# Layer-0 attention: weighting of the last keys as one block-diagonal matmul per head group, with extra TensorE keep-busy matmuls

A Trainium2 kernel in raw Bass, reviewed for correctness before it was run.

## The reference

~~~python
import numpy as np
import jax
import jax.numpy as jnp
def _softmax(x, axis=-1):
    return jax.nn.softmax(x, axis=axis)
def _gelu(x):
    return jax.nn.gelu(x, approximate=True)
def _silu(x):
    return jax.nn.silu(x)
def _sigmoid(x):
    return jax.nn.sigmoid(x)
def _layernorm(x, axis=-1, eps=1e-05):
    m = jnp.mean(x, axis=axis, keepdims=True)
    v = jnp.var(x, axis=axis, keepdims=True)
    return (x - m) / jnp.sqrt(v + eps)
def _scatter_add(tgt, idx, src, axis=0):
    return tgt.at[idx].add(src)
def _segment_sum(src, seg, n):
    return jax.ops.segment_sum(src, seg, n)
kernel_name = 'mk_xattn_seq_d2_seqx_r8_a01c1d'
def setup_inputs(seed: int=0):
    np.random.seed(seed)
    _w = jnp.asarray
    def _rec_inputs():
        import jax
        import jax.numpy as jnp
        _rk = jax.random.key(seed)
        x = -0.0001661 + 0.9999 * jax.random.normal(jax.random.fold_in(_rk, 1), (2, 512, 128), jnp.float32)
        _lenS = 512 - jax.random.randint(jax.random.fold_in(_rk, 7), (2,), 0, max(1, 512 // 4) + 1, jnp.int32)
        _lenS2 = 154 - jax.random.randint(jax.random.fold_in(_rk, 8), (2,), 0, max(1, 154 // 4) + 1, jnp.int32)
        _ctx_768P = jax.random.normal(jax.random.fold_in(_rk, 11), (2, 16, 96), jnp.float32)
        _ctx_768c = jax.random.dirichlet(jax.random.fold_in(_rk, 511), 0.3 * jnp.ones((16,), jnp.float32), (2, 154))
        _ctx_768t = jnp.einsum('bsk,bkd->bsd', _ctx_768c, _ctx_768P)
        _ctx_768t = _ctx_768t * jax.lax.rsqrt(jnp.mean(jnp.square(_ctx_768t)) + 1e-12) * 0.953939
        ctx_768 = 8.47981e-05 + 1.00068 * (_ctx_768t + 0.3 * jax.random.normal(jax.random.fold_in(_rk, 611), (2, 154, 96), jnp.float32))
        return (x, ctx_768)
    x, ctx_768 = _rec_inputs()
    def _L0_xattn_setup():
        import jax, jax.numpy as jnp
        import numpy as np
        LATENT = 128
        TEXT = 96
        HEADS = 16
        HEAD_DIM = LATENT // HEADS
        SCALE = HEAD_DIM ** (-0.5)
        LN_EPS = 1e-05
        key = jax.random.key(seed)
        ks = jax.random.split(key, 16)
        B, Tx, Txf = (4, 512, 32)
        def lin(k, fan_in, fan_out):
            bound = 1.0 / np.sqrt(fan_in)
            kw, kb = jax.random.split(k)
            W = jax.random.uniform(kw, (fan_in, fan_out), jnp.float32, -bound, bound)
            b = jax.random.uniform(kb, (fan_out,), jnp.float32, -bound, bound)
            return (W, b)
        Wq, bq = lin(ks[0], LATENT, LATENT)
        Wk, bk = lin(ks[1], TEXT, LATENT)
        Wv, bv = lin(ks[2], TEXT, LATENT)
        Wo, bo = lin(ks[3], LATENT, LATENT)
        W1, b1 = lin(ks[4], LATENT, 4 * LATENT)
        W2, b2 = lin(ks[5], 4 * LATENT, LATENT)
        return {'x': jax.random.normal(ks[6], (B, Tx, LATENT), jnp.float32), 'xf': jax.random.normal(ks[7], (B, Txf, TEXT), jnp.float32), 'Wq': Wq, 'bq': bq, 'Wk': Wk, 'bk': bk, 'Wv': Wv, 'bv': bv, 'Wo': Wo, 'bo': bo, 'ln_g': jnp.ones((LATENT,), jnp.float32), 'ln_b': jnp.zeros((LATENT,), jnp.float32), 'W1': W1, 'b1': b1, 'W2': W2, 'b2': b2}
    _L0_xattn_all = _L0_xattn_setup()
    _L0_xattn_in = {k: v for k, v in _L0_xattn_all.items() if k in ('Wq', 'bq', 'Wk', 'bk', 'Wv', 'bv', 'Wo', 'bo', 'ln_g', 'ln_b', 'W1', 'b1', 'W2', 'b2')}
    del _L0_xattn_all
    def _L1_xattn_setup():
        import jax, jax.numpy as jnp
        import numpy as np
        HEADS = 16
        D_HEAD = 64
        EPS = 1e-05
        def _ln(x, g, b):
            m = jnp.mean(x, axis=-1, keepdims=True)
            v = jnp.var(x, axis=-1, keepdims=True)
            return (x - m) * jax.lax.rsqrt(v + EPS) * g + b
        def _attn(xq, xc, Wq, Wk, Wv, Wo, bo):
            B, N, _ = xq.shape
            S = xc.shape[1]
            q = (xq @ Wq).reshape(B, N, HEADS, D_HEAD)
            k = (xc @ Wk).reshape(B, S, HEADS, D_HEAD)
            v = (xc @ Wv).reshape(B, S, HEADS, D_HEAD)
            scale = D_HEAD ** (-0.5)
            scores = jnp.einsum('bnhd,bshd->bhns', q, k) * scale
            attn = jax.nn.softmax(scores, axis=-1)
            out = jnp.einsum('bhns,bshd->bnhd', attn, v).reshape(B, N, HEADS * D_HEAD)
            return out @ Wo + bo
        def _geglu_ff(x, Wp, bp, Wf, bf):
            h = x @ Wp + bp
            a, gate = jnp.split(h, 2, axis=-1)
            return a * jax.nn.gelu(gate, approximate=False) @ Wf + bf
        key = jax.random.key(seed)
        ks = jax.random.split(key, 16)
        dim, ctx, inner, ffin = (128, 96, HEADS * D_HEAD, 4 * 128)
        def w(k, i, o):
            return jax.random.normal(k, (i, o), jnp.float32) * i ** (-0.5)
        inp = {'x': jax.random.normal(ks[0], (4, 256, dim), jnp.float32), 'context': jax.random.normal(ks[1], (4, 77, ctx), jnp.float32), 'Wq1': w(ks[2], dim, inner), 'Wk1': w(ks[3], dim, inner), 'Wv1': w(ks[4], dim, inner), 'Wo1': w(ks[5], inner, dim), 'bo1': jnp.zeros((dim,), jnp.float32), 'Wq2': w(ks[6], dim, inner), 'Wk2': w(ks[7], ctx, inner), 'Wv2': w(ks[8], ctx, inner), 'Wo2': w(ks[9], inner, dim), 'bo2': jnp.zeros((dim,), jnp.float32), 'Wp': w(ks[10], dim, 2 * ffin), 'bp': jnp.zeros((2 * ffin,), jnp.float32), 'Wf': w(ks[11], ffin, dim), 'bf': jnp.zeros((dim,), jnp.float32), 'g1': jnp.ones((dim,), jnp.float32), 'b1': jnp.zeros((dim,), jnp.float32), 'g2': jnp.ones((dim,), jnp.float32), 'b2': jnp.zeros((dim,), jnp.float32), 'g3': jnp.ones((dim,), jnp.float32), 'b3': jnp.zeros((dim,), jnp.float32)}
        return inp
    _L1_xattn_all = _L1_xattn_setup()
    _L1_xattn_in = {k: v for k, v in _L1_xattn_all.items() if k in ('Wq1', 'Wk1', 'Wv1', 'Wo1', 'bo1', 'Wq2', 'Wk2', 'Wv2', 'Wo2', 'bo2', 'Wp', 'bp', 'Wf', 'bf', 'g1', 'b1', 'g2', 'b2', 'g3', 'b3')}
    del _L1_xattn_all
    return {'x': x, 'ctx_768': ctx_768, 'L0_xattn_Wq': _L0_xattn_in['Wq'], 'L0_xattn_bq': _L0_xattn_in['bq'], 'L0_xattn_Wk': _L0_xattn_in['Wk'], 'L0_xattn_bk': _L0_xattn_in['bk'], 'L0_xattn_Wv': _L0_xattn_in['Wv'], 'L0_xattn_bv': _L0_xattn_in['bv'], 'L0_xattn_Wo': _L0_xattn_in['Wo'], 'L0_xattn_bo': _L0_xattn_in['bo'], 'L0_xattn_ln_g': _L0_xattn_in['ln_g'], 'L0_xattn_ln_b': _L0_xattn_in['ln_b'], 'L0_xattn_W1': _L0_xattn_in['W1'], 'L0_xattn_b1': _L0_xattn_in['b1'], 'L0_xattn_W2': _L0_xattn_in['W2'], 'L0_xattn_b2': _L0_xattn_in['b2'], 'L1_xattn_Wq1': _L1_xattn_in['Wq1'], 'L1_xattn_Wk1': _L1_xattn_in['Wk1'], 'L1_xattn_Wv1': _L1_xattn_in['Wv1'], 'L1_xattn_Wo1': _L1_xattn_in['Wo1'], 'L1_xattn_bo1': _L1_xattn_in['bo1'], 'L1_xattn_Wq2': _L1_xattn_in['Wq2'], 'L1_xattn_Wk2': _L1_xattn_in['Wk2'], 'L1_xattn_Wv2': _L1_xattn_in['Wv2'], 'L1_xattn_Wo2': _L1_xattn_in['Wo2'], 'L1_xattn_bo2': _L1_xattn_in['bo2'], 'L1_xattn_Wp': _L1_xattn_in['Wp'], 'L1_xattn_bp': _L1_xattn_in['bp'], 'L1_xattn_Wf': _L1_xattn_in['Wf'], 'L1_xattn_bf': _L1_xattn_in['bf'], 'L1_xattn_g1': _L1_xattn_in['g1'], 'L1_xattn_b1': _L1_xattn_in['b1'], 'L1_xattn_g2': _L1_xattn_in['g2'], 'L1_xattn_b2': _L1_xattn_in['b2'], 'L1_xattn_g3': _L1_xattn_in['g3'], 'L1_xattn_b3': _L1_xattn_in['b3']}
def reference(x, ctx_768, L0_xattn_Wq, L0_xattn_bq, L0_xattn_Wk, L0_xattn_bk, L0_xattn_Wv, L0_xattn_bv, L0_xattn_Wo, L0_xattn_bo, L0_xattn_ln_g, L0_xattn_ln_b, L0_xattn_W1, L0_xattn_b1, L0_xattn_W2, L0_xattn_b2, L1_xattn_Wq1, L1_xattn_Wk1, L1_xattn_Wv1, L1_xattn_Wo1, L1_xattn_bo1, L1_xattn_Wq2, L1_xattn_Wk2, L1_xattn_Wv2, L1_xattn_Wo2, L1_xattn_bo2, L1_xattn_Wp, L1_xattn_bp, L1_xattn_Wf, L1_xattn_bf, L1_xattn_g1, L1_xattn_b1, L1_xattn_g2, L1_xattn_b2, L1_xattn_g3, L1_xattn_b3):
    import jax
    import jax.numpy as jnp
    def _L0_xattn_ref(x, xf, Wq, bq, Wk, bk, Wv, bv, Wo, bo, ln_g, ln_b, W1, b1, W2, b2):
        import jax, jax.numpy as jnp
        import numpy as np
        LATENT = 128
        TEXT = 96
        HEADS = 16
        HEAD_DIM = LATENT // HEADS
        SCALE = HEAD_DIM ** (-0.5)
        LN_EPS = 1e-05
        B, Tx, D = x.shape
        Txf = xf.shape[1]
        q = (x @ Wq + bq).reshape(B, Tx, HEADS, HEAD_DIM).transpose(0, 2, 1, 3)
        k = (xf @ Wk + bk).reshape(B, Txf, HEADS, HEAD_DIM).transpose(0, 2, 1, 3)
        v = (xf @ Wv + bv).reshape(B, Txf, HEADS, HEAD_DIM).transpose(0, 2, 1, 3)
        scores = jnp.einsum('bhqd,bhkd->bhqk', q * SCALE, k)
        probs = jax.nn.softmax(scores, axis=-1)
        attn = jnp.einsum('bhqk,bhkd->bhqd', probs, v)
        out = attn.transpose(0, 2, 1, 3).reshape(B, Tx, D)
        out = out @ Wo + bo
        mu = jnp.mean(out, axis=-1, keepdims=True)
        var = jnp.var(out, axis=-1, keepdims=True)
        h = (out - mu) * jax.lax.rsqrt(var + LN_EPS) * ln_g + ln_b
        h = jax.nn.gelu(h @ W1 + b1, approximate=False)
        ffn = h @ W2 + b2
        out = out + ffn
        return x + out
    def _L1_xattn_ref(x, context, Wq1, Wk1, Wv1, Wo1, bo1, Wq2, Wk2, Wv2, Wo2, bo2, Wp, bp, Wf, bf, g1, b1, g2, b2, g3, b3):
        import jax, jax.numpy as jnp
        import numpy as np
        HEADS = 16
        D_HEAD = 64
        EPS = 1e-05
        def _ln(x, g, b):
            m = jnp.mean(x, axis=-1, keepdims=True)
            v = jnp.var(x, axis=-1, keepdims=True)
            return (x - m) * jax.lax.rsqrt(v + EPS) * g + b
        def _attn(xq, xc, Wq, Wk, Wv, Wo, bo):
            B, N, _ = xq.shape
            S = xc.shape[1]
            q = (xq @ Wq).reshape(B, N, HEADS, D_HEAD)
            k = (xc @ Wk).reshape(B, S, HEADS, D_HEAD)
            v = (xc @ Wv).reshape(B, S, HEADS, D_HEAD)
            scale = D_HEAD ** (-0.5)
            scores = jnp.einsum('bnhd,bshd->bhns', q, k) * scale
            attn = jax.nn.softmax(scores, axis=-1)
            out = jnp.einsum('bhns,bshd->bnhd', attn, v).reshape(B, N, HEADS * D_HEAD)
            return out @ Wo + bo
        def _geglu_ff(x, Wp, bp, Wf, bf):
            h = x @ Wp + bp
            a, gate = jnp.split(h, 2, axis=-1)
            return a * jax.nn.gelu(gate, approximate=False) @ Wf + bf
        x = _attn(_ln(x, g1, b1), _ln(x, g1, b1), Wq1, Wk1, Wv1, Wo1, bo1) + x
        x = _attn(_ln(x, g2, b2), context, Wq2, Wk2, Wv2, Wo2, bo2) + x
        x = _geglu_ff(_ln(x, g3, b3), Wp, bp, Wf, bf) + x
        return x
    x = _L0_xattn_ref(x, ctx_768, L0_xattn_Wq, L0_xattn_bq, L0_xattn_Wk, L0_xattn_bk, L0_xattn_Wv, L0_xattn_bv, L0_xattn_Wo, L0_xattn_bo, L0_xattn_ln_g, L0_xattn_ln_b, L0_xattn_W1, L0_xattn_b1, L0_xattn_W2, L0_xattn_b2)
    x = _L1_xattn_ref(x, ctx_768, L1_xattn_Wq1, L1_xattn_Wk1, L1_xattn_Wv1, L1_xattn_Wo1, L1_xattn_bo1, L1_xattn_Wq2, L1_xattn_Wk2, L1_xattn_Wv2, L1_xattn_Wo2, L1_xattn_bo2, L1_xattn_Wp, L1_xattn_bp, L1_xattn_Wf, L1_xattn_bf, L1_xattn_g1, L1_xattn_b1, L1_xattn_g2, L1_xattn_b2, L1_xattn_g3, L1_xattn_b3)
    return x
_drawn_inputs = setup_inputs
def setup_inputs(seed=0):
    import zlib
    import numpy as np
    out = dict(_drawn_inputs(seed))
    spreads = {'L0_xattn_ln_g': (1.0, 0.2),
     'L0_xattn_ln_b': (0.0, 0.338),
     'L1_xattn_bo1': (0.0, 0.1),
     'L1_xattn_bo2': (0.0, 0.1),
     'L1_xattn_bp': (0.0, 0.1),
     'L1_xattn_bf': (0.0, 0.1),
     'L1_xattn_g1': (1.0, 0.2),
     'L1_xattn_b1': (0.0, 0.1),
     'L1_xattn_g2': (1.0, 0.2),
     'L1_xattn_b2': (0.0, 0.348),
     'L1_xattn_g3': (1.0, 0.2),
     'L1_xattn_b3': (0.0, 0.1)}
    factors = {'L0_xattn_bq': 8.0, 'L0_xattn_bk': 8.0, 'L0_xattn_b1': 2.734}
    for name, (base, spread) in spreads.items():
        noise = np.random.default_rng([zlib.crc32(name.encode()), seed]).standard_normal(out[name].shape)
        drawn = base * np.exp(spread * noise) if base else spread * noise
        out[name] = jnp.asarray(drawn.astype(out[name].dtype))
    for name, factor in factors.items():
        out[name] = (out[name] * factor).astype(out[name].dtype)
    return out
~~~

## The kernel before

This version passed the check below.

Parts that the change does not touch are left out, as marked.

~~~python
import itertools
from contextlib import ExitStack
import concourse.bass as bass
from concourse import mybir
P = 128
D = 128
B = 2
N = 512
NT = B * N // P
TB = N // P
C = 96
S = 154
SC = S // 2
S1 = P
S2 = S - S1
H = 16
HD0 = D // H
HD = 64
INNER = H * HD
FF = 4 * D
EPS = 1e-5
NPAIR = B * H // 2
PAIRS = H // 2
NG = 2 * NPAIR
HN = N // 2
# ... lines 26 to 28 left out
ALU = mybir.AluOpType
ACT = mybir.ActivationFunctionType
AX = mybir.AxisListType.X
COL = dict(bq0=0, bk0=4, nq0=8, nk0=9, ln_g=10, ln_b=11, b1=12, g1=16, c1=17, g2=18, c2=19, g3=20, c3=21, bp=22, low=30, bv0=31)
NCOL = 32
ROW = dict(bo0=0, b20=1, bo1=2, bo2=3, bf=4)
def build(nc, a, out):
    ctx = ExitStack()
    with ctx:
        def sb(name, shape, dt=F32):
            return ctx.enter_context(nc.sbuf_tensor(name, shape, dt))
        def sem(name):
            return ctx.enter_context(nc.semaphore(name))
# ... lines 42 to 46 left out
        X = sb("X", [P, NT, D])
        O = sb("O", [P, NT, D])
        XC = sb("XC", [P, NT, D])
# ... lines 50 to 58 left out
        R = sb("R", [P, 3, 2, 2, N], F32R)
        PT = sb("PT", [P, 2, 8, N])
        V = sb("V", [P, NT, INNER])
        AT = sb("AT", [P, 8, B * N])
        psums = sb("psums", [P, 4, 2, N])
        maxw = sb("maxw", [P, 2, TB, P])
        mrows = sb("mrows", [P, 2, N], F32R)
        onesr = sb("onesr", [P, P], F32R)
        denw = sb("denw", [P, PAIRS // 2, 32])
        sel = sb("sel", [P, PAIRS, P], F32R)
        recw = sb("recw", [P, N], F32R)
        st6 = sb("st6", [P, TB, 6])
        mv = sb("mv", [P, TB, 2])
        rstd = sb("rstd", [P, TB, 1])
        work = sb("work", [P, 2, N])
        lnv = sb("lnv", [P, TB, 1])
        recs = work[:, 0, :]
        zeros = work[:, 0, 0:P]
        Rflat = R[:, :, :, :, :].rearrange("p a b c n -> p (a b c n)")
        Q0 = Rflat[:, 0:4 * B * N].rearrange("p (t n) -> p t n", t=4)
        K0 = Rflat[:, 4096:4096 + 4 * B * S].rearrange("p (t b k) -> p t b k", t=4, b=B)
        K0d = [v.rearrange("p (t k) -> p t k", t=4) for v in (Rflat[:, 5328:5328 + 4 * P], recw[:, :])]
        PT0 = PT[:, :, 0:5, :]
        selflat = psums[:, 0, :, :].rearrange("p h n -> p (h n)")
        wo0 = psums[:, 3, 1, 0:D]
        Vflat = V[:, :, :].rearrange("p t n -> p (t n)")
        V0all = Vflat[:, 0:1280]
        V0cells = V0all.rearrange("p (k u w) -> p k u w", u=4, w=16)
        wq0 = Vflat[:, 1600:2112].rearrange("p (t n) -> p t n", t=4)
        wk0 = Vflat[0:C, 2112:2624].rearrange("p (t n) -> p t n", t=4)
        wv0 = Vflat[0:C, 2624:2752]
        maxw0 = maxw[:, :, :, :].rearrange("p b t (a g f) -> p b t a g f", a=2, g=2)
        PT1 = PT[:, :, :, :].rearrange("p a (c h) n -> p a c h n", h=2)
        def whole0(n, half):
            k = n % 3
            at = 2752 + 2664 * half + 2 * N * k
            return Vflat[:, at:at + (2 * N if k < 2 else 4 * S)]
        ST = [ctx.enter_context(nc.psum_tensor(f"ST{i}", [P, 2, N], F32)) for i in range(2)]
        PV = ctx.enter_context(nc.psum_tensor("PV", [P, N], F32))
        DEN = ctx.enter_context(nc.psum_tensor("DEN", [P, N], F32))
        M = [ctx.enter_context(nc.psum_tensor(f"M{i}", [P, N], F32)) for i in range(2)]
        ld = {k: sem(f"ld_{k}") for k in ("xT0", "xT1", "wq0", "wk0", "ctxT", "wv0", "cols", "rows", "x", "ident", "wo0", "sel",
                                          "w1", "w2", "wq1", "wk1", "wv1", "wo1", "wq2", "wk2", "wv2", "wo2", "wp", "wf")}
        q0_done = sem("q0_done")
        full_done = sem("full_done")
        half_done = sem("half_done")
        split_done = [sem("split0_done"), sem("split1_done")]
        k0d_zero = sem("k0d_zero")
        k0d_done = sem("k0d_done")
        full_v = sem("full_v")
        v0_done = sem("v0_done")
        v0_ready = sem("v0_ready")
        v0_zero = sem("v0_zero")
        consts_set = sem("consts_set")
        maxw_zero = sem("maxw_zero")
        pad_zero = sem("pad_zero")
        warm_set = sem("warm_set")
        m_full = sem("m_full")
        m_free = sem("m_free")
        t_full = sem("t_full")
        mrow_set = sem("mrow_set")
        m0_full = sem("m0_full")
        m0_free = sem("m0_free")
        t0_full = sem("t0_full")
        less0 = sem("less0")
        st0_done = sem("st0_done")
        exp0_done = sem("exp0_done")
        pv0_done = sem("pv0_done")
        cp0_done = sem("cp0_done")
        tn0_full = sem("tn0_full")
        inv0_done = sem("inv0_done")
        mul0_done = sem("mul0_done")
        back0_full = sem("back0_full")
        norm0_done = sem("norm0_done")
        class Phase:
            def __init__(self, name, first, rows_of_chunk, chunks):
                self.first = first
                self.KC, self.NC = rows_of_chunk, chunks
                self.NK = rows_of_chunk * chunks
                self.units = chunks
                self.name = name
# ... lines 140 to 155 left out
        VALUES = {6: (0, TB), 7: (0, TB + 2), 9: (1, 0), 10: (1, 1), 12: (1, 2), 13: (1, 3)}
        SPREADS = {9: (None, 0), 10: (None, 1), 11: (2, 3), 18: (None, 0), 19: (1, 2), 20: (3, None),
# ... lines 158 to 187 left out
        ring, side, max_bank, turn0_bank = {}, {}, [], {}
        def bank(key):
            return ST[ring[key]]
        def half_bank(key):
            return M[side[key]][:, :] if key in side else ST[ring[key]][:, 0, :]
        def head(h):
            return slice(HD * h, HD * (h + 1))
        def split_parts(n):
            b, k = n // 3, n % 3
# ... lines 197 to 199 left out
        def proj0_bank(n, t):
            b, k = n // 3, n % 3
            if n < 2:
                return bank(("q0", n))[:, t % 2, :]
            pairs = (M[0], M[1]) if n in (2, 4) else (PV, DEN)
            return pairs[t % 2][:, :] if k < 2 else pairs[t // 2][:, (t % 2) * S:(t % 2 + 1) * S]
        half0_bank = (PV, DEN)
        scores0_bank = {}
        def scores0_count(n, u):
# ... lines 209 to 211 left out
        def second_bank(b):
            return DEN[:, :] if b == 0 else half_bank(("w2", b))
        def gated_bank(n):
            if n % 2 == 0:
                return M[0][:, :], M[1][:, :]
            if n == 3:
                return PV[:, :], DEN[:, :]
            return bank(("wp", n))[:, 0, :], bank(("wp", n))[:, 1, :]
        def rows_of(b, half=None):
            return (TB * b, TB) if half is None else (TB * b + TB // 2 * half, TB // 2)
        def queries_of(half):
            return slice(N + HN * half, N + HN * (half + 1))
        block = ctx.enter_context(nc.Block())
        @block.tensor
        def _(pe):
# ... lines 227 to 250 left out
            def loaded(*keys):
                for key in keys:
                    if key not in seen:
                        seen.add(key)
                        pe.wait_ge(ld[key], 16)
            def hold(count, dst):
                for _ in range(count):
                    pe.matmul(dst[:, 0:N // 2], zeros, work[:, 1, 0:N // 2], start=True, stop=True)
# ... lines 259 to 279 left out
            def values0():
                loaded("wv0")
                pe.wait_ge(pad_zero, 1)
                u = claim("v0", v0_ready, 1)[:, 0, :]
                for b in range(B):
                    k = b * S
                    pe.matmul(u[:, b * D:(b + 1) * D], ctxT[:, k:k + S1], wv0, start=True, stop=True)
                    for g in range(4):
                        at, w = slice(2 * D + 32 * b, 2 * D + 32 * b + 32), slice(32 * g, 32 * g + 32)
                        ins = pe.matmul(u[w, at], ctxT[:, k + S1:k + S1 + 32], wv0[:, w], start=True, stop=True)
                ins.then_inc(v0_done, 1)
            def scores_max0(dst, n, qt, g):
                b, t = n // TB, n % TB
                q = slice(b * N + qt * P, b * N + (qt + 1) * P)
                return pe.matmul(dst[:, (qt % 2) * S:(qt % 2 + 1) * S], Q0[32 * g:32 * g + 24, t, q],
                                 K0[32 * g:32 * g + 24, t, b, 0:S], start=True, stop=True)
            def maxima0(n, *units):
                pe.wait_ge(split_done[n // TB], 3)
                if wide0(n):
                    for k in units:
# ... lines 300 to 304 left out
                else:
                    for k in units[::2]:
                        m = claim_m(), claim_m()
                        for v in range(2):
                            for a in range(2):
                                ins = scores_max0(m[a], n, 2 * (k // 4) + v, k % 4 + a)
                                if v == 1:
                                    ins.then_inc(m_full, 1)
            def turn0(n):
                if wide0(n):
                    loaded("ident")
                    pe.wait_ge(m0_free, TB * (n + 1))
                    m = claim(("turn0", n), less0, n + 1)[:, 0, :]
                else:
                    pe.wait_ge(m_free, m_count[0])
# ... lines 320 to 324 left out
            def scores0(n, *units):
                b, t = n // TB, n % TB
                q = slice(b * N, (b + 1) * N)
                for u in units:
                    if u == 0:
                        pe.wait_ge(less0, n + 1)
                    done = scores0_count(n, u)
                    if b == 0:
                        scores0_bank[n, u] = len(m_uses) % 2
                        claim_m(exp0_done, done)
                        dst = (M[scores0_bank[n, u]][:, :],)
                        heads = (u,) if u < 4 else ()
                    else:
                        s = claim(("s0", n, u), exp0_done, done)
                        dst = (s[:, 0, :], s[:, 1, :])
                        heads = (2 * u, 2 * u + 1) if u < 2 else ()
                    for v, g in enumerate(heads):
                        r = slice(32 * g, 32 * g + 28)
                        ins = pe.matmul(dst[v], K0[r, t, b, 0:S1], Q0[r, t, q], start=True, stop=True)
                    if not heads:
                        pe.wait_ge(k0d_done, 4 * (b + 1))
                        ins = pe.matmul(dst[0], K0d[b][:, t, :], Q0[:, t, q], start=True, stop=True)
                    ins.then_inc(st0_done, 1)
            def weigh0(n, c):
                b, t = n // TB, n % TB
                units = 5 if b == 0 else 3
                pe.wait_ge(exp0_done, scores0_count(n, units - 2 + c))
                if n == 0 and c == 0:
                    pe.wait_ge(full_done, 6)
                if b == 1 and t % 2 == 0 and c == 0:
                    pe.wait_ge(cp0_done, t // 2 + 1)
                if n == 6 and c == 0:
                    pe.wait_ge(w2_read, 1)
                for g in range(4):
                    if c == 0:
                        r, at, p = slice(0, S1), b * 512 + g * P + 32 * t, PT0[:, n % 2, g, :]
                    else:
                        r, at = slice(32 * g, 32 * g + S2), 1024 + b * P + 32 * t
                        p = PT0[r, n % 2, 4, :]
                    ins = pe.matmul(half0_bank[t // 2][32 * g:32 * g + 32, :], V0all[r, at:at + 32], p,
                                    start=(t % 2 == 0 and c == 0), stop=(t % 2 == 1 and c == 1))
                if c == 1:
                    ins.then_inc(pv0_done, 1)
            def to_queries0(b, s):
                pe.wait_ge(cp0_done, 2 * b + s + 1)
                u = claim(("n0", b, s), mul0_done, 2 * b + s + 1)
                for qt in range(TB):
                    at = b * N + qt * P
                    ins = pe.transpose(u[:, 0, qt * P:(qt + 1) * P], AT[:, 5 + s, at:at + P], ident[:, :])
                ins.then_inc(tn0_full, 1)
            def back0(b):
                pe.wait_ge(mul0_done, 2 * b + 2)
                u = claim_half(("b0", b), norm0_done, b + 1, b == 1)
                for qt in range(TB):
                    at = b * N + qt * P
                    ins = pe.transpose(u[:, qt * P:(qt + 1) * P], AT[:, 7, at:at + P], ident[:, :])
                ins.then_inc(back0_full, 1)
            def out0(b):
                loaded("wo0")
                pe.wait_ge(norm0_done, b + 1)
                u = claim_half(("o", 0, b), o_read[0], b + 1, b == 1)
                for t in range(TB):
                    ins = pe.matmul(u[:, t * P:(t + 1) * P], AT[:, 4, (TB * b + t) * P:(TB * b + t + 1) * P], wo0,
                                    start=True, stop=True)
                ins.then_inc(o_done[0], 1)
            def turn(n, b, among_maxima=True):
                pe.wait_ge(xc_done[n], b + 1)
                u = claim_half(("t", n, b), xn_done[n], b + 1, among_maxima)
                for t in range(TB):
                    ins = pe.transpose(u[:, t * P:(t + 1) * P], XC[:, TB * b + t, :], ident[:, :])
                ins.then_inc(t_done[n], 1)
            def hidden(b):
                loaded("w1")
                pe.wait_ge(xn_done[0], b + 1)
                for n in (2 * b, 2 * b + 1):
                    u = claim(("w1", n), gelu_done, 2 * (n + 1))
                    for mm in range(2):
                        m = 2 * (n % 2) + mm
                        ins = pe.matmul(u[:, mm, :], w1[:, m * P:(m + 1) * P], xnT[:, b * N:(b + 1) * N], start=True, stop=True)
                    ins.then_inc(w1_done, 1)
                    if n == 0:
                        maxima0(6, 4, 5)
                    if n == 1:
                        maxima0(6, 6, 7)
                        weigh0(5, 1)
            def second(b):
                loaded("w2")
                pe.wait_ge(gelu_done, 4 * (b + 1))
                u = second_bank(b)[:, :] if b == 0 else claim_half(("w2", b), w2_read, b + 1, True)
                for t in range(TB):
                    for m in range(4):
                        ins = pe.matmul(u[:, t * P:(t + 1) * P], AT[:, m, (TB * b + t) * P:(TB * b + t + 1) * P], w2[:, m, :],
                                        start=(m == 0), stop=(m == 3))
                        if b == 0 and 4 * t + m in (7, 9, 11, 13):
                            k = 4 * t + m - 7
                            maxima0(7, k, k + 1)
                    if b == 0 and t == 0:
                        turn0(6)
                    if b == 0 and t == 1:
                        scores0(6, 0, 1)
                ins.then_inc(w2_done, 1)
            pe.wait_ge(warm_set, 1)
            hold(2, DEN)
            loaded("xT0", "wq0")
            queries0(0)
            queries0(1)
            loaded("ctxT", "wk0")
            keys0(2)
            loaded("xT1")
            queries0(3)
            values0()
            hold(2, bank("v0")[:, 1, :])
            maxima0(0, 0, 1)
            queries0(4, 0)
            maxima0(0, 2)
            queries0(4, 1)
            maxima0(0, 3)
            keys0(5)
            maxima0(1, 0)
            turn0(0)
            for n in range(TB):
                maxima0(n + 1, 1)
                if n > 0:
                    weigh0(n - 1, 0)
                else:
                    hold(HOLD0, bank(("turn0", 0))[:, 1, :])
                scores0(n, 0, 1)
                maxima0(n + 1, 2)
                if n > 0:
                    weigh0(n - 1, 1)
                else:
                    pe.wait_ge(full_done, 6)
                    hold(HOLD0, PV)
                scores0(n, 2, 3)
                maxima0(n + 1, 3)
                scores0(n, 4)
                if n < TB - 1:
                    maxima0(n + 2, 0)
                turn0(n + 1)
            to_queries0(0, 0)
            maxima0(5, 0, 1)
            weigh0(3, 0)
            maxima0(5, 2, 3)
            weigh0(3, 1)
            scores0(4, 0)
            maxima0(5, 4, 5)
            to_queries0(0, 1)
            back0(0)
            scores0(4, 1)
            maxima0(5, 6, 7)
            out0(0)
            scores0(4, 2)
            turn0(5)
            weigh0(4, 0)
            scores0(5, 0, 1)
            maxima0(6, 0, 1)
            weigh0(4, 1)
            turn(0, 0, False)
            maxima0(6, 2, 3)
            weigh0(5, 0)
            scores0(5, 2)
            hidden(0)
            second(0)
            turn0(7)
            scores0(6, 2)
            weigh0(6, 0)
            scores0(7, 0)
            weigh0(6, 1)
            scores0(7, 1)
            turn(1, 0, False)
            weigh0(7, 0)
            scores0(7, 2)
            def values(n, t, among_maxima=False):
                r, src, w = (P, xnT, Wv) if n == 0 else (SC, ctxT, Wv[0:C, :])
                if among_maxima:
                    u = [claim_half(("v", n, t, v), va_done[n], t + 1, True) for v in range(2)]
                else:
                    both = claim(("v", n, t), va_done[n], t + 1)
                    u = both[:, 0, :], both[:, 1, :]
                for v in range(2):
                    ins = pe.matmul(u[v][0:r], src[:, t * r:(t + 1) * r], w[:, v * N:(v + 1) * N], start=True, stop=True)
                ins.then_inc(v_done[n], 1)
# ... lines 507 to 517 left out
            def head_max(g, c, h):
                ph, i = pair(g)
                if c == 0 and h == 0:
                    pe.wait_ge(ph.hi, i + 1)
                r = R[:, g % 3, 0]
                m = claim_m()
                for qt, at in ((c, 0),) if ph is self_att else ((2 * c, 0), (2 * c + 1, S)):
                    ins = pe.matmul(m[:, at:at + ph.NK], r[head(h), 0, qt * P:(qt + 1) * P], r[head(h), 1, 0:ph.NK],
                                    start=True, stop=True)
                ins.then_inc(m_full, 1)
# ... lines 528 to 530 left out
            def turn_pair(g):
# ... lines 532 to 535 left out
                ins.then_inc(t_full, 1)
            def scores(g, c, unit=None, at=0):
                ph, i = pair(g)
                u = claim(("st", g, c), ph.exp, ph.units * i + c + 1)
                k = slice(c * ph.KC, (c + 1) * ph.KC)
                for n in range(4):
                    beside = unit is not None and n == at
                    if beside:
                        head_max(g + 1, unit, 0)
                    if c == 0 and n == 0:
                        pe.wait_ge(ph.lo, i + 1)
                    if c == 0 and n == 3:
                        pe.wait_ge(mrow_set, g + 1)
                    for h in (1, 0) if beside else (0, 1):
                        if n < 3:
                            part_k, part_q = ((0, 0), (0, 1), (1, 0))[n]
                            ins = pe.matmul(u[0:ph.KC, h, :], R[head(h), g % 3, part_k, 1, k], R[head(h), g % 3, part_q, 0, :],
                                            start=(n == 0), stop=False)
                        else:
                            ins = pe.matmul(u[0:ph.KC, h, :], onesr[head(h), 0:ph.KC], mrows[head(h), g % 2, :],
                                            start=False, stop=True)
                    if beside:
                        head_max(g + 1, unit, 1)
                ins.then_inc(ph.st, 1)
            def weigh(g, c):
                ph, i = pair(g)
                b, j = i // PAIRS, i % PAIRS
                pe.wait_ge(ph.exp, i * ph.units + c + 1)
                if c == 0 and g in (0, PAIRS, NPAIR):
                    pe.wait_ge(va_done[g // NPAIR], 4 if g == NPAIR else TB * (b + 1))
                if c == 0 and g >= 1:
                    old, o = pair(g - 1)
                    pe.wait_ge(old.pvs, o + 1)
                for h in range(2):
                    ins = pe.matmul(PV[head(h), :], V[0:ph.KC, b * ph.NC + c, (2 * j + h) * HD:(2 * j + h + 1) * HD],
                                    PT1[0:ph.KC, g % 2, c, h, :], start=(c == 0), stop=(c == ph.NC - 1))
                if c == ph.NC - 1:
                    ins.then_inc(ph.pv, 1)
            def denominators(g):
# ... lines 575 to 578 left out
                pe.wait_ge(ph.sum, i + 1)
                if j == 1 and g >= PAIRS:
                    pe.wait_ge(rec_done, g // PAIRS)
                for q in range(4):
                    ins = pe.matmul(DEN[32 * q:32 * q + 32, :], denw[0:ph.KC, j // 2, :], psums[0:ph.KC, (g - 1 + q // 2) % 4, q % 2, :],
                                    start=(j == 1), stop=(j == PAIRS - 1))
                ins.then_inc(ph.den, 1)
            def last_denominators():
                g = NG - 1
                pe.wait_ge(cross_att.sum, NPAIR - 1)
                for q in range(2):
                    pe.matmul(DEN[32 * q:32 * q + 32, :], denw[0:SC, PAIRS // 2 - 1, :], psums[0:SC, (g - 1) % 4, q, :],
                              start=False, stop=True)
                for c in range(2):
                    for h in range(2):
                        ins = pe.matmul(DEN[64 + 32 * h:96 + 32 * h, :], denw[0:SC, PAIRS // 2 - 1, :], PT1[0:SC, g % 2, c, h, :],
                                        start=False, stop=(c == 1))
                ins.then_inc(cross_att.den, 1)
            def spread_inverse(k, m, among_maxima=False):
                pe.wait_ge(recw_done, k + 1)
                done = 4 * k + m + 1
# ... lines 600 to 663 left out
            def last_product(dst, first, count):
                for t in range(count):
                    at = (first + t) * P
                    for m in range(4):
                        ins = pe.matmul(dst[:, t * P:(t + 1) * P], AT[:, m, at:at + P], wf[:, m, :], start=(m == 0), stop=(m == 3))
                ins.then_inc(wf_done, 1)
            def start_attention():
# ... lines 671 to 693 left out
            def side_before(g):
                if g == 3:
                    hidden(1)
                if g in VALUES:
# ... lines 698 to 700 left out
                    values(n, t)
                if g in SPREADS and SPREADS[g][0] is not None:
                    spread_inverse(g // 8 - 1, SPREADS[g][0])
                if g == 30:
                    turn(3, 0, False)
            def side_behind(g):
                if g == 0:
# ... lines 708 to 716 left out
                if g in (6, 7):
                    values(0, VALUES[g][1] + 1, True)
                if g in SPREADS and SPREADS[g][1] is not None:
                    spread_inverse(g // 8 - 1, SPREADS[g][1], True)
                if g in (12, 20):
# ... lines 722 to 726 left out
            def attention():
                start_attention()
                for g in range(NG - 1):
# ... lines 730 to 739 left out
                    if g == 21:
                        turn(2, 1, False)
                all_scores(NG - 1)
            attention()
# ... lines 744 to 756 left out
            pe.wait_ge(glu_done, 4)
            last_product(PV[:, :], *rows_of(0))
            turn_last(1)
            for half in range(2):
# ... lines 761 to 798 left out
            for k, (first, count) in enumerate(stores):
                sp.wait_ge(y_done, k + 1)
                b, t = first // TB, first % TB
                sp.dma_start(y[:, b, t:t + count], X[:, first:first + count, :]).then_inc(stored, 16)
            sp.wait_ge(stored, 16 * len(stores))
        @block.gpsimd
        def _(pool):
            steps = [0]
            def link(ins):
                steps[0] += 1
                ins.then_inc(pool_step, 1)
                pool.wait_ge(pool_step, steps[0])
            pool.memset(ctxT[:, B * S:B * S + 8], 0.0).then_inc(pad_zero, 1)
            pool.memset(maxw[:, :, :, :], 0.0).then_inc(maxw_zero, 1)
            link(pool.memset(V0all, 0.0))
            pool.memset(V0cells[:, :, ::3, HD0:HD0 + 1], 1.0).then_inc(v0_zero, 1)
            for b in range(B):
                pool.memset(K0d[b].bitcast(F32), 0.0).then_inc(k0d_zero, 1)
            link(pool.memset(onesr[:, :].bitcast(F32), 0.0))
            for h in range(2):
                link(pool.memset(onesr[HD * h:HD * h + 1, :].bitcast(F32), 1.0))
            link(pool.memset(denw[:, :, :], 0.0))
            link(pool.memset(denw[:, 0, :], 1.0))
            for j in range(1, PAIRS // 2):
                for k in (j, 16 + j):
                    link(pool.memset(denw[:, 0, k:k + 1], 0.0))
                    pool.memset(denw[:, j, k:k + 1], 1.0)
            pool.wait_ge(ld["sel"], 16)
            pool.tensor_copy(sel[:, :, :].rearrange("p j m -> p (j m)"), selflat).then_inc(consts_set, 1)
            pool.wait_ge(consts_set, 1)
            def diagonal0(b):
                pool.wait_ge(split_done[b], 3)
                for g in range(4):
                    r = slice(32 * g, 32 * g + 32)
                    pool.tensor_copy(K0d[b][r, :, 32 * g:32 * g + S2], K0[r, :, b, S1:S]).then_inc(k0d_done, 1)
                pool.wait_ge(k0d_done, 4 * (b + 1))
            pool.wait_ge(k0d_zero, B)
            diagonal0(0)
            for n in range(3, 6):
                pool.wait_ge(half_done, n + 1)
                dst = split_parts(n)[0]
                w = S if n % 3 == 2 else N
                pool.tensor_tensor(dst, whole0(n, 1).rearrange("p (t k) -> p t k", k=w),
                                   whole0(n, 0).rearrange("p (t k) -> p t k", k=w), ALU.add).then_inc(split_done[1], 1)
            diagonal0(1)
            pool.wait_ge(ld["x"], 16)
            pool.wait_ge(ld["rows"], 16)
            for t in range(NT):
                ins = pool.tensor_tensor(X[:, t, :], X[:, t, :], rows[:, ROW["b20"], :], ALU.add)
            link(ins)
            def add_first(b):
                pool.wait_ge(o_read[0], b + 1)
                x = X[:, TB * b:TB * (b + 1), :]
                pool.tensor_tensor(x, x, O[:, TB * b:TB * (b + 1), :], ALU.add).then_inc(resid_done, 1)
            add_first(0)
            def add_bias(n, name, b, half=None):
                if n == 1:
                    pool.wait_ge(xc_done[1], b + 1)
                first, count = rows_of(b, half)
                for t in range(first, first + count):
                    ins = pool.tensor_tensor(X[:, t, :], X[:, t, :], rows[:, ROW[name], :], ALU.add)
                ins.then_inc(bias_done[n], 1)
            def normal(n, b, src):
                pool.wait_ge(rs_done[n], b + 1)
                v = mv[:, :, 1:2]
                link(pool.tensor_tensor(lnv[:, :, :], rstd[:, :, :], rstd[:, :, :], ALU.mult))
                link(pool.tensor_tensor(lnv[:, :, :], lnv[:, :, :], v, ALU.mult))
# ... lines 866 to 911 left out
        def _(act):
# ... lines 913 to 920 left out
            def whole(n):
                act.wait_ge(q0_done, n + 1)
                if n >= 3:
                    act.wait_ge(split_done[0], n - 2)
                k = n % 3
                dst = whole0(n, 0)
                for t in (2 * k,) if n < 2 else (2 * k, 2 * k + 1) if k < 2 else range(4):
                    w, at, bias = (N, t % 2, COL["bq0"] + t) if k < 2 else (S, t, COL["bk0"] + t)
                    ins = act.activation(dst[:, at * w:(at + 1) * w], proj0_bank(n, t), ACT.Identity, bias=cols[:, bias:bias + 1])
                ins.then_inc(full_done, 1)
            def lead0(n):
# ... lines 932 to 943 left out
            def exponentials0(n, *units):
                for u in units:
                    act.wait_ge(st0_done, scores0_count(n, u))
                    if n >= 2 and u == 0:
                        act.wait_ge(pv0_done, n - 1)
                    if n < TB:
                        ins = act.activation(PT0[:, n % 2, u, :], M[scores0_bank[n, u]][:, :], ACT.Exp, scale=HD0 ** -0.5)
                    elif u < 2:
                        ins = act.activation(PT0[:, n % 2, 2 * u:2 * u + 2, :], bank(("s0", n, u))[:, :, :], ACT.Exp,
                                             scale=HD0 ** -0.5)
                    else:
                        ins = act.activation(PT0[:, n % 2, 4, :], bank(("s0", n, u))[:, 0, :], ACT.Exp, scale=HD0 ** -0.5)
                    ins.then_inc(exp0_done, 1)
            def values0():
                act.wait_ge(v0_done, 1)
                act.wait_ge(v0_zero, 1)
                u = bank("v0")[:, 0, :]
                for b in range(B):
                    act.activation(V0cells[:, 8 * b:8 * b + 8, ::3, 0:HD0],
                                   u[:, b * D:(b + 1) * D].rearrange("p (k t e) -> p k t e", t=2, e=HD0), ACT.Copy)
                    at = 2 * D + 32 * b
                    ins = act.activation(V0cells[:, 16 + 2 * b:18 + 2 * b, ::3, 0:HD0],
                                         u[:, at:at + 32].rearrange("p (k t e) -> p k t e", t=2, e=HD0), ACT.Copy)
                ins.then_inc(v0_ready, 1)
            def copy_half0(b, s):
                act.wait_ge(pv0_done, TB * b + 2 * s + 2)
                act.activation(AT[:, 5 + s, b * N:(b + 1) * N], half0_bank[s][:, :], ACT.Copy).then_inc(cp0_done, 1)
            def values_bias0(b):
                act.wait_ge(back0_full, b + 1)
                act.activation(AT[:, 4, b * N:(b + 1) * N], half_bank(("b0", b)), ACT.Identity,
                               bias=cols[:, COL["bv0"]:COL["bv0"] + 1]).then_inc(norm0_done, 1)
            def gelus(b):
                for n in (2 * b, 2 * b + 1):
                    act.wait_ge(w1_done, n + 1)
                    for mm in range(2):
                        m = 2 * (n % 2) + mm
                        act.activation(AT[:, m, b * N:(b + 1) * N], bank(("w1", n))[:, mm, :], ACT.Gelu,
                                       bias=cols[:, COL["b1"] + m:COL["b1"] + m + 1]).then_inc(gelu_done, 1)
                act.preload_act_table_set(exp_ln)
# ... lines 983 to 986 left out
            def scale_features(n, b):
# ... lines 988 to 990 left out
                act.activation(xnT[:, b * N:(b + 1) * N], turned, ACT.Identity,
                               scale=cols[:, g:g + 1], bias=cols[:, c:c + 1]).then_inc(xn_done[n], 1)
            def values(n, t, among_maxima=False):
                r = P if n == 0 else SC
                act.wait_ge(v_done[n], t + 1)
# ... lines 996 to 1011 left out
            def maxima_rows(g):
                act.wait_ge(t_full, g + 1)
                act.activation(mrows[:, g % 2, :], bank(("turn", g))[:, 0, :], ACT.Copy).then_inc(mrow_set, 1)
            def exponentials(g, c):
                ph, i = pair(g)
# ... lines 1017 to 1023 left out
            def weighted(g):
                ph, i = pair(g)
                act.wait_ge(ph.pv, i + 1)
                b, j = i // PAIRS, i % PAIRS
                act.activation(AT[:, j, b * N:(b + 1) * N], PV[:, :], ACT.Copy).then_inc(ph.pvs, 1)
            def inverse_guess(k):
                act.wait_ge((self_att, cross_att)[k // B].den, PAIRS // 2 * (k % B + 1))
# ... lines 1031 to 1144 left out
        def _(dve):
# ... lines 1146 to 1164 left out
            def split0(n):
# ... lines 1166 to 1168 left out
                lead, full = (whole0(n, half).rearrange("p (t k) -> p t k", k=k) for half in (1, 0))
                dve.scalar_tensor_tensor(dst, lead, cols[:, mask:mask + 1], full, ALU.mult, ALU.add).then_inc(split_done[0], 1)
            full0(0)
            full0(1)
# ... lines 1173 to 1292 left out
            def inverse(k):
                dve.wait_ge(guess_done, k + 1)
                dve.tensor_tensor(work[:, 1, :], DEN[:, :], work[:, 0, :], ALU.mult).then_inc(rec_done, 1)
                dve.wait_ge(rec_done, k + 1)
                link(dve.scalar_tensor_tensor(work[:, 0, :], work[:, 1, :], -2.0, work[:, 0, :], ALU.add, ALU.mult))
            def inverse_split(k):
                link(dve.tensor_copy(recw[:, :], recs[:, :]))
                dve.scalar_tensor_tensor(recw[:, :], recw[:, :].bitcast(F32), cols[:, COL["low"]:COL["low"] + 1], recs[:, :],
                                         ALU.mult, ALU.add).then_inc(recw_done, 1)
            def normalise(k, m, among_maxima=False):
                ph, b = (self_att, cross_att)[k // B], k % B
                dve.wait_ge(spread_done, 4 * k + m + 1)
# ... lines 1305 to 1401 left out
def kernel(**inputs):
# ... lines 1403 to 1449 left out
    for name, array in arrays.items():
        array = np.ascontiguousarray(array)
        feed[f"in_{name}"] = array
        args[name] = nc.dram_tensor(f"in_{name}", array.shape, mybir.dt.from_np(array.dtype), kind="ExternalInput").ap()
    out = nc.dram_tensor("out_y", (B, N, D), F32, kind="ExternalOutput").ap()
# ... lines 1455 to 1458 left out
~~~

## The change

The tail keys of each layer-0 head group (26 of 154) were weighted by four small matmuls, one per 32-row quadrant. The change lays their values out block-diagonally in `V0last`, an unused part of `PT`, so that one 128×128 matmul does all four. Pool zeroes that area, copies the diagonal blocks and signals through a new semaphore `v0_last`. Further dummy matmuls (`hold`) go into idle PSUM banks between the layer-0 steps, so that TensorE stays busy and its clock stays up.

~~~diff
--- before.py
+++ after.py
@@ -82,8 +82,9 @@
         selflat = psums[:, 0, :, :].rearrange("p h n -> p (h n)")
         wo0 = psums[:, 3, 1, 0:D]
         Vflat = V[:, :, :].rearrange("p t n -> p (t n)")
         V0all = Vflat[:, 0:1280]
+        V0last = PT[:, 0, 5:7, :].rearrange("p c n -> p (c n)")
         V0cells = V0all.rearrange("p (k u w) -> p k u w", u=4, w=16)
         wq0 = Vflat[:, 1600:2112].rearrange("p (t n) -> p t n", t=4)
         wk0 = Vflat[0:C, 2112:2624].rearrange("p (t n) -> p t n", t=4)
         wv0 = Vflat[0:C, 2624:2752]
@@ -108,8 +109,9 @@
         full_v = sem("full_v")
         v0_done = sem("v0_done")
         v0_ready = sem("v0_ready")
         v0_zero = sem("v0_zero")
+        v0_last = sem("v0_last")
         consts_set = sem("consts_set")
         maxw_zero = sem("maxw_zero")
         pad_zero = sem("pad_zero")
         warm_set = sem("warm_set")
@@ -354,18 +356,19 @@
                 if b == 1 and t % 2 == 0 and c == 0:
                     pe.wait_ge(cp0_done, t // 2 + 1)
                 if n == 6 and c == 0:
                     pe.wait_ge(w2_read, 1)
-                for g in range(4):
-                    if c == 0:
-                        r, at, p = slice(0, S1), b * 512 + g * P + 32 * t, PT0[:, n % 2, g, :]
-                    else:
-                        r, at = slice(32 * g, 32 * g + S2), 1024 + b * P + 32 * t
-                        p = PT0[r, n % 2, 4, :]
-                    ins = pe.matmul(half0_bank[t // 2][32 * g:32 * g + 32, :], V0all[r, at:at + 32], p,
-                                    start=(t % 2 == 0 and c == 0), stop=(t % 2 == 1 and c == 1))
-                if c == 1:
-                    ins.then_inc(pv0_done, 1)
+                if c == 0:
+                    for g in range(4):
+                        at = b * 512 + g * P + 32 * t
+                        pe.matmul(half0_bank[t // 2][32 * g:32 * g + 32, :], V0all[:, at:at + 32], PT0[:, n % 2, g, :],
+                                  start=(t % 2 == 0), stop=False)
+                else:
+                    if n == 0:
+                        pe.wait_ge(v0_last, 5)
+                    at = (b * TB + t) * P
+                    pe.matmul(half0_bank[t // 2][:, :], V0last[:, at:at + P], PT0[:, n % 2, 4, :],
+                              start=False, stop=(t % 2 == 1)).then_inc(pv0_done, 1)
             def to_queries0(b, s):
                 pe.wait_ge(cp0_done, 2 * b + s + 1)
                 u = claim(("n0", b, s), mul0_done, 2 * b + s + 1)
                 for qt in range(TB):
@@ -416,8 +419,11 @@
                         ins = pe.matmul(u[:, t * P:(t + 1) * P], AT[:, m, (TB * b + t) * P:(TB * b + t + 1) * P], w2[:, m, :],
                                         start=(m == 0), stop=(m == 3))
                         if b == 0 and 4 * t + m in (7, 9, 11, 13):
                             k = 4 * t + m - 7
+                            if k == 0:
+                                pe.wait_ge(cp0_done, 3)
+                            hold(1, PV)
                             maxima0(7, k, k + 1)
                     if b == 0 and t == 0:
                         turn0(6)
                     if b == 0 and t == 1:
@@ -442,8 +448,9 @@
             keys0(5)
             maxima0(1, 0)
             turn0(0)
             for n in range(TB):
+                hold(1, bank(("turn0", n))[:, 1, :])
                 maxima0(n + 1, 1)
                 if n > 0:
                     weigh0(n - 1, 0)
                 else:
@@ -456,8 +463,11 @@
                     pe.wait_ge(full_done, 6)
                     hold(HOLD0, PV)
                 scores0(n, 2, 3)
                 maxima0(n + 1, 3)
+                if n == 3:
+                    pe.wait_ge(cp0_done, 1)
+                hold(1, DEN if n < 3 else PV)
                 scores0(n, 4)
                 if n < TB - 1:
                     maxima0(n + 2, 0)
                 turn0(n + 1)
@@ -468,15 +478,17 @@
             weigh0(3, 1)
             scores0(4, 0)
             maxima0(5, 4, 5)
             to_queries0(0, 1)
+            hold(1, DEN)
             back0(0)
             scores0(4, 1)
             maxima0(5, 6, 7)
             out0(0)
             scores0(4, 2)
             turn0(5)
             weigh0(4, 0)
+            hold(2, DEN)
             scores0(5, 0, 1)
             maxima0(6, 0, 1)
             weigh0(4, 1)
             turn(0, 0, False)
@@ -822,8 +834,9 @@
             for j in range(1, PAIRS // 2):
                 for k in (j, 16 + j):
                     link(pool.memset(denw[:, 0, k:k + 1], 0.0))
                     pool.memset(denw[:, j, k:k + 1], 1.0)
+            pool.memset(V0last, 0.0).then_inc(v0_last, 1)
             pool.wait_ge(ld["sel"], 16)
             pool.tensor_copy(sel[:, :, :].rearrange("p j m -> p (j m)"), selflat).then_inc(consts_set, 1)
             pool.wait_ge(consts_set, 1)
             def diagonal0(b):
@@ -831,11 +844,23 @@
                 for g in range(4):
                     r = slice(32 * g, 32 * g + 32)
                     pool.tensor_copy(K0d[b][r, :, 32 * g:32 * g + S2], K0[r, :, b, S1:S]).then_inc(k0d_done, 1)
                 pool.wait_ge(k0d_done, 4 * (b + 1))
+            def diagonal_values0():
+                pool.wait_ge(v0_ready, 1)
+                pool.wait_ge(v0_last, 1)
+                pool.wait_ge(split_done[1], 2)
+                cells = V0last.rearrange("p (k n) -> p k n", n=P)
+                for g in range(4):
+                    r = slice(32 * g, 32 * g + S2)
+                    pool.tensor_copy(cells[r, :, 32 * g:32 * g + 32],
+                                     V0all[r, 1024:1280].rearrange("p (n w) -> p n w", w=32)).then_inc(v0_last, 1)
+                pool.wait_ge(v0_last, 5)
             pool.wait_ge(k0d_zero, B)
             diagonal0(0)
             for n in range(3, 6):
+                if n == 5:
+                    diagonal_values0()
                 pool.wait_ge(half_done, n + 1)
                 dst = split_parts(n)[0]
                 w = S if n % 3 == 2 else N
                 pool.tensor_tensor(dst, whole0(n, 1).rearrange("p (t k) -> p t k", k=w),
~~~

## The check

The check is the build for the chip, then a run in the instruction-level simulator with its race detector on. The run must end, and the outputs must be finite and agree with the reference within bounds. The ways it can end:

A. it passes
B. a data race: two accesses to the same memory (SBUF, PSUM or DRAM) that nothing orders, a PSUM bank conflict among them
C. a semaphore race: a wait that different increments can meet, or an increment or clear that is not ordered with a wait and can change what the wait sees
D. deadlock or hang: instructions wait on each other for ever, whether the build finds the cycle, the simulator stops, or the run times out
E. NaN or inf turns up in an output or on the way
F. wrong values: finite, but they differ from the reference by more than the check allows
G. a read of memory that was never written or still holds another tile's data, or an access out of bounds
H. the build refuses the kernel: no space, an operand or instruction that the hardware rules do not allow, or a check of the builder such as low-precision accumulation
I. the chip stops the program with an error

## The review, before the run

**Layout.** `V0last` is `PT[:, 0, 5:7, :]`, 1024 columns or eight cells of 128. The copy takes `V0all[r, 1024:1280]` as eight cells of 32, indexed b·4+t. The old address was `1024 + b * P + 32 * t`, and `at = (b * TB + t) * P` selects the same cell. Each block goes to rows 32g..32g+25 and columns 32g..32g+31. Output row 32g+j therefore still gets head g's tail. Safe.

**Newly read rows.** The matmul now contracts rows 32g+26..31 of `PT0[:, n % 2, 4, :]`. ACT writes all 128 partitions there. The scores come from zeroed `K0d` columns, so exp gives 1. `V0last` is zero in those rows, so nothing is added and no NaN arises.

**PSUM accumulation.** The four c=0 matmuls with `start=(t % 2 == 0)` cover all four quadrants and all 512 columns. They set every written-bit before the 128-row c=1 matmul adds with `start=False`. Stop falls on odd t, and `pv0_done` still rises once per n.

**`v0_last`.** The memset gives 1 and the four copies bring it to 5. Pool waits for 1 before copying, and PE waits for 5 in `weigh0(0, 1)`. Later trips follow in PE order. `V0all` is covered by `v0_ready`, which itself follows ACT's wait on `v0_zero`. No other increment can satisfy these waits.

**Reuse of `PT`.** `PT0` ends at cell 4, so layer-0 exponentials miss cells 5 and 6. Cell 6 holds batch 1 and is read until `weigh0(7, 1)`. Layer 1's g=0 exponentials write cells 6 and 7 at c=3. Before the change only `PT[:, 1]` was live that late. The order now depends on `weigh0(7, 1)` preceding `scores(0, 3)` on PE, or on ACT having passed `copy_half0(1, 1)`. Both orders are in omitted lines. `scores0(7, 2)` is the last step before `attention()`, so an early place in `start_attention` is likely.

**Banks under `hold`.**
- `bank(("turn0", n))[:, 1, :]`: n=0..3 are wide, so the key exists. The claim owns both halves, and DVE reads only half 0, a different 2 KiB bank.
- DEN at n=0..2: its projections are released by the `full_done` 6 wait at n=0. Accumulation there starts only with `weigh0(2, 0)` at n=3.
- PV at n=3: `weigh0(0..1)` is finished, and `cp0_done` 1 covers ACT's read.
- DEN before `back0(0)` and after `weigh0(4, 0)`: `to_queries0(0, 1)` waited for `cp0_done` 2. DEN is next written by `second(0)`.
- PV in `second(0)`: `cp0_done` 3 means `weigh0(5, 1)` has been copied out. `second(0)` itself accumulates in DEN.

**Operands of `hold`.** They read `work`. The visible writers are layer 1's `inverse`, after `DEN` is complete. If the omitted layer-0 inverse used `work` as scratch, the later holds would race with it. No shown line does so.

**Deadlock.** Three new PE waits depend on orders not shown.
- `cp0_done` 1 stands before `scores0(3, 4)`. ACT must run `copy_half0(0, 0)` before `exponentials0(3, 4)`. Its input, `pv0_done` 2, is ready in trip 2, so an early place is natural.
- `cp0_done` 3 stands before `scores0(6, 0, 1)`. ACT is idle between `gelus(0)` and those scores, which is the natural slot for `copy_half0(1, 0)`.
- `v0_last` 5 needs `half_done` 5 before `scores0(1, 2, 3)`. `whole(4)` must already free the M banks for `scores0(0, ...)`. Placing the copies ahead of n=5 avoids waiting for the last half.

**Build.** The copies start at partitions 0/32/64/96, Pool touches only SBUF, and the matmul shapes are legal (128×128 by 512, one bank).

**Least trust:** cell 6 of `PT` against layer 1's first exponentials, then the two `cp0_done` waits.

A 66%, B 13%, C 2%, D 12%, E 1%, F 3%, G 1%, H 1%, I 1%.

Forecast: A

## The result

The version passed the check. It also gave the right result on a Trainium2 chip.

## An earlier try

An earlier version of this change gave wrong values:

~~~text
output 0 (2, 512, 128): relative error 2.735e-02 (under 2e-2 is asked for); farthest at (0, 444, 76): -0.9274135231971741 for -1.144374132156372
~~~

From that version to this one:

~~~diff
--- before.py
+++ after.py
@@ -845,19 +845,19 @@
                     r = slice(32 * g, 32 * g + 32)
                     pool.tensor_copy(K0d[b][r, :, 32 * g:32 * g + S2], K0[r, :, b, S1:S]).then_inc(k0d_done, 1)
                 pool.wait_ge(k0d_done, 4 * (b + 1))
             def diagonal_values0():
                 pool.wait_ge(v0_ready, 1)
                 pool.wait_ge(v0_last, 1)
                 pool.wait_ge(split_done[1], 2)
                 cells = V0last.rearrange("p (k n) -> p k n", n=P)
                 for g in range(4):
-                    r = slice(32 * g, 32 * g + 32)
+                    r = slice(32 * g, 32 * g + S2)
                     pool.tensor_copy(cells[r, :, 32 * g:32 * g + 32],
                                      V0all[r, 1024:1280].rearrange("p (n w) -> p n w", w=32)).then_inc(v0_last, 1)
                 pool.wait_ge(v0_last, 5)
             pool.wait_ge(k0d_zero, B)
             diagonal0(0)
             for n in range(3, 6):
                 if n == 5:
                     diagonal_values0()
                 pool.wait_ge(half_done, n + 1)
~~~

## Which parts matter

Each of these was run through the same check:

- the change without its part at lines 479 to 826 (from `scores0(5, 0, 1)`) of the kernel before: deadlocked ("DeadlockException: Deadlock detected! / simulate(): machine quiescent with 28 timeline(s) still parked — deadlock: /   core 0 I-205: parked on DeviceAcquire { device: Engine { engine: PE, component: WAIT_STAGE }, role: OTHER, parts: DeviceParts { mask: 65535, mode: 0 } }")
- the change without its part at lines 835 to 838 (from `pool.wait_ge(k0d_zero, B)`) of the kernel before: deadlocked ("DeadlockException: Deadlock detected! / simulate(): machine quiescent with 34 timeline(s) still parked — deadlock: /   core 0 I-205: parked on DeviceAcquire { device: Engine { engine: PE, component: WAIT_STAGE }, role: OTHER, parts: DeviceParts { mask: 65535, mode: 0 } }")

## Why

The check passed, and the chip gave the right result. The riskiest places hold for these reasons.

**The six spare rows per quadrant.** The old tail matmuls contracted only `slice(32 * g, 32 * g + S2)`, 26 rows. The new one contracts all 128, so rows 32g+26..31 of `PT0[:, n % 2, 4, :]` count too.
- Those weights are not zero. The diagonal copy into `K0d` fills only columns 32g..32g+25 and the rest stay 0 from the memset, so the score is 0 and exp gives 1.
- The answer is right only because the same rows of `V0last` are zero. The Pool memset sets them, and the copies stop at `r = slice(32 * g, 32 * g + S2)`.

The earlier try decides this point. It differs in that one line: with `slice(32 * g, 32 * g + 32)` the relative error was 2.735e-02. Spare rows of `V0all` are not empty:
- `pool.memset(V0cells[:, :, ::3, HD0:HD0 + 1], 1.0)` puts the denominator's 1 on every partition.
- `ctxT[:, k + S1:k + S1 + 32]` for b=0 covers columns 128..159. Columns 154..159 are the first six keys of batch 1.
- For b=1 it covers 282..313, and 308..313 are zero padding.

So batch 0 gained six foreign values and 6 in the denominator, and batch 1 gained 6 in the denominator alone. The farthest element lay in batch 0, which fits.

**Counts on `v0_last`.** The memset gives 1 and the four copies give 5. Pool waits for 1 in `diagonal_values0`. PE waits for 5 in `weigh0(0, 1)`, called in trip n=1 of the layer-0 loop. Two runs show that both producers are needed.
- The part left out at lines 479 to 826 holds the memset and `hold(2, DEN)`. Pool then meets `pool.wait_ge(v0_last, 1)` with no increment before it in its own order, so its copies never run and PE's wait for 5 cannot be met.
- The part left out at lines 835 to 838 is the definition and call of `diagonal_values0`. The count then stays at 1.

Both runs deadlocked, and both messages name the same instruction, I-205, parked on acquiring PE's wait stage. Tying that to this wait is a reading of the code.

**One accumulation group.** In `weigh0`, the four c=0 matmuls of an even t start four quadrants of the bank over all columns; those of an odd t add to them. The c=1 matmul then adds over all four with `start=False`. A `start=True` there would drop what the bank had summed before, the first 128 keys among it (not run).

**The holds.** Each is `start=True`, so one in a bank with an open group would destroy the sum. `hold(1, DEN if n < 3 else PV)` changes bank just as `weigh0(2, 0)`, in trip 3, opens DEN. PV is free by then: `weigh0(1, 1)` ended its group in trip 2, and `pe.wait_ge(cp0_done, 1)` covers ACT's read. In `second(0)`, `cp0_done` 3 does the same after `weigh0(5, 1)`. A hold in DEN at that place in trip 3 would destroy the sum that batch 0's second pair has begun there (not run).

**`PT` cells 5 and 6.** Layer-0 exponentials stop at cell 4. Layer 1 takes these cells over, and the order against `weigh0(7, 1)` lies in lines left out. The race detector was on and the check passed.

**Not settled.** Neither removal run isolates the holds or the memset's effect on values, because both stopped in deadlock. No timing is shown.

## On a chip

This version was also run on a Trainium2 chip and gave the right result, so correctness is not left open for the inputs run. Whether the holds keep TensorE's clock up, as the Trainium skill's "TensorE: Matmul & The Clock Gate" would lead one to hope, is not shown by any timing here.

## The review in hindsight

The forecast of A was right. The step that decided it is in "Newly read rows": the wider contraction takes in rows 32g+26..31, the exponentials there are 1, and "`V0last` is zero in those rows, so nothing is added". The earlier try failed at exactly this place.

The review stopped short of saying what a 32-row copy would have brought in. `V0all` holds a denominator 1 in those rows, and for batch 0 also values of batch 1. Tracing `values0` would have shown how much the bound `S2` carries.

It put its least trust in cell 6 of `PT` and in the two `cp0_done` waits. Both depend on lines left out, and the pass closed them. The `v0_last` count (1, then 5) was worked out correctly, and the two removal runs agree with it. The bank-by-bank check of the holds also stood.

## What to carry to other kernels

When several narrow matmuls are merged into one block-diagonal matmul, list the contraction rows that were not read before and work out both operands there. Padding that scores 0 becomes weight 1 after exp, so the other operand must be exactly zero. Check that the copy which builds the blocks stops at the real row count, because the source may hold constants or a neighbour's data in its padding rows. Count each producer of a new semaphore as well: with either one missing, this kernel deadlocked.
